# A change to a kernel

A Trainium2 kernel in raw Bass. Each change is traced through the code before it is run; then its result is given, and at the end why.

## The inputs

The reference program's inputs, by name, type and shape:

~~~text
x: float32 [16, 256, 256]
ctx_768: float32 [16, 256, 192]
L0_xattn_ln1_g: float32 [256]
L0_xattn_ln1_b: float32 [256]
L0_xattn_ln2_g: float32 [256]
L0_xattn_ln2_b: float32 [256]
L0_xattn_ln3_g: float32 [256]
L0_xattn_ln3_b: float32 [256]
L0_xattn_sa_wq: float32 [256, 1024]
L0_xattn_sa_wk: float32 [256, 1024]
L0_xattn_sa_wv: float32 [256, 1024]
L0_xattn_sa_wo: float32 [1024, 256]
L0_xattn_sa_bo: float32 [256]
L0_xattn_ca_wq: float32 [256, 1024]
L0_xattn_ca_wk: float32 [192, 1024]
L0_xattn_ca_wv: float32 [192, 1024]
L0_xattn_ca_wo: float32 [1024, 256]
L0_xattn_ca_bo: float32 [256]
L0_xattn_ff_w1: float32 [256, 2048]
L0_xattn_ff_b1: float32 [2048]
L0_xattn_ff_w2: float32 [1024, 256]
L0_xattn_ff_b2: float32 [256]
~~~

## The kernel

This version passes the check below. Parts that the changes do not touch are left out, as marked.

~~~python
from contextlib import ExitStack
import concourse.bass as bass
from concourse import mybir
F32 = mybir.dt.float32
F32R = mybir.dt.float32r
ACT = mybir.ActivationFunctionType
ALU = mybir.AluOpType
AX = mybir.AxisListType
P = 128
B, S, D = 16, 256, 256
DC = 192
H, DH = 16, 64
DA = H * DH
FF = 4 * D
KD = D // P
TT = S // P
PAIRS = H // 2
SLOTS = B * PAIRS
ATT = 2 * SLOTS
XW = TT * D
SCALE = float(DH) ** -0.5
EPS = 1e-5
CH = 1024
HC = CH // 2
NCH = 6
HALF = PAIRS // 2
# ... lines 27 to 29 left out
PIECES = ((0, 0), (1, 0), (2, 0), (0, 1), (1, 1), (0, 2), (1, 2), (2, 1), (2, 2), (0, 3), (1, 3), (2, 3))
QUARTERS = (2, 5, 6, 7)
OWN = (slice(0, 64), slice(64, 128))
OTHER = (slice(64, 128), slice(0, 64))
K1, Q1, K2 = range(3)
COPIES = 4
AHEAD = 3
def sequence(n):
    return n if n < B else (n - HOLD) % B
class Slot:
    def __init__(self, c, count, per=1):
        self.c, self.count, self.per = c, count, per
    def has(self, k):
        return 0 <= k < self.count
    def wait(self, eng, sem, k, unit=1, short=0):
# ... lines 45 to 47 left out
        seq = sequence(n) if self.per == 1 else 2 * n
# ... lines 49 to 53 left out
def block_kernel(nc, x, ctxt, ln1_g, ln1_b, ln2_g, ln2_b, ln3_g, ln3_b, sa_wq, sa_wk, sa_wv, sa_wo,
                 sa_bo, ca_wq, ca_wk, ca_wv, ca_wo, ca_bo, ff_w1, ff_b1, ff_w2, ff_b2, out):
    ctx = ExitStack()
    with ctx:
# ... lines 58 to 61 left out
        def sem(name):
            return ctx.enter_context(nc.semaphore(name))
        WA = sb("WA", [P, NCH, 2, CH], F32R)
        WB = sb("WB", [P, NCH, 2, CH], F32R)
        WO = sb("WO", [P, PAIRS, 2, D], F32R)
        XR = sb("XR", [P, HOLD * XW])
        QKS = sb("QKS", [P, 2, 4, S], F32R)
        HT = sb("HT", [P, 2, 2, KD, S], F32R)
        CT = sb("CT", [P, 2, 3, S], F32R)
        VR = sb("VR", [P, 2, TT, 2, 256], F32R)
        PT = sb("PT", [P, 2, 2 * TT * S])
        PH = sb("PH", [P, 2, 2 * TT * S], F32R)
        PL = sb("PL", [P, 2 * TT * S], F32R)
        RX = sb("RX", [P, 2, 2, 3, S], F32R)
        XN = sb("XN", [P, XW])
        HF = sb("HF", [P, XW])
        RB = sb("RB", [P, 2, S])
        VF = sb("VF", [P, S])
        ON = sb("ON", [P, 2, S])
        OT = sb("OT", [P, 2, TT * P], F32R)
        STG = sb("STG", [P, CH])
        IDN = sb("IDN", [P, P])
        BOUT = sb("BOUT", [P, D])
# ... lines 85 to 96 left out
        VB = pb("VB", [P, 512])
        S1 = pb("S1", [P, 2, 512])
        PTB = pb("PTB", [P, 2, 512])
        PVB = pb("PVB", [P, 512])
        WOP = pb("WOP", [P, 512])
        DS = nc.dram_tensor("denominators", (4, 32, P), F32, kind="Internal").ap()
        def near(n):
            return (XN if n % 2 else HF)[:, :]
# ... lines 105 to 107 left out
        def raw(n):
            if n < 4:
                t = PT[:, n // 2, n % 2 * HC:(n % 2 + 1) * HC]
            elif n < 6:
                t = STG[:, (n - 4) * HC:(n - 3) * HC]
            else:
                t = XR[:, (n - 4) * XW:(n - 3) * XW]
            return t.rearrange("p (k c) -> p k c", k=KD)
        def piece_cols(n):
            return slice(PIECES[n][1] * QW, (PIECES[n][1] + 1) * QW)
        def pieces_for(m, p):
            return PIECES.index((m, p // 2)) + 1
        d_x = [sem(f"d_x{n}") for n in range(HOLD)]
        d_sv = [sem(f"d_sv{n}") for n in range(HOLD)]
        d_g1 = sem("d_g1")
        d_sm = sem("d_sm")
# ... lines 124 to 129 stand in the diff
        d_fs = [sem(f"d_fs{n}") for n in range(2)]
        d_fl = [sem(f"d_fl{n}") for n in range(2)]
        d_dup = [sem(f"d_dup{n}") for n in range(2)]
        d_ds = [sem(f"d_ds{n}") for n in range(4)]
        d_rb = [sem(f"d_rb{n}") for n in range(2)]
        s_whi = sem("s_whi")
        s_wlo = sem("s_wlo")
        s_ph = sem("s_ph")
        s_sc = sem("s_sc")
        s_pw = sem("s_pw")
        s_oh = sem("s_oh")
        s_ow = sem("s_ow")
        s_id0 = sem("s_id0")
        s_id = sem("s_id")
        s_ini = sem("s_ini")
        s_ring = sem("s_ring")
        class Stages:
            def __init__(self):
                self.pe_qk = sem("pe_qk")
                self.pe_v = sem("pe_v")
                self.pe_s = sem("pe_s")
# ... lines 151 to 153 left out
                self.pe_h = sem("pe_h")
# ... lines 155 to 163 left out
                self.dve_vf = sem("dve_vf")
                self.dve_ad = sem("dve_ad")
                self.dve_lo = sem("dve_lo")
# ... lines 167 to 189 left out
                for k in range(KD):
                    for wp, ap in ((0, 0), (0, 1), (1, 0)):
                        yield self.W[:, w + k, wp, :], HT[:, par, ap, k, :]
            def kv_passes(self, w, par):
                if not self.cross:
                    yield from self.h_passes(w, par)
                    return
                for chunk, wp, tile in ((w, 0, 0), (w, 0, 2), (w, 1, 0), (w + 1, 0, 1), (w + 1, 1, 1)):
                    yield self.W[:, chunk, wp, :], CT[:, par, tile, :]
        attentions = (Attention(0, WA), Attention(1, WB))
        def pe_first_rows(e, k, bank):
            e.wait_ge(a.dve_xn, 1)
            for t in range(TT):
                last = e.transpose(bank[:, S + t * P:S + (t + 1) * P],
                                   XN[:, t * D + k * P:t * D + (k + 1) * P], IDN[:, :])
# ... lines 205 to 213 stand in the diff
                e.wait_ge(d_dup[c % 2], 16 * COPIES * (c // 2 + 1))
                sl.wait(e, a.act_exp, 2 * c)
                for i in range(2):
                    for qt in range(TT):
                        q = RX[:, c % 2, i, Q1, qt * P:(qt + 1) * P]
                        o = S1[:, i, qt * S:(qt + 1) * S]
                        e.matmul(o, q, RX[:, c % 2, i, K1, :], start=True, stop=False)
                        last = e.matmul(o, q, RX[:, c % 2, i, K2, :], start=False, stop=True)
                    last.then_inc(a.pe_s, 1)
        def pe_values(e, sl, v):
            n, p = divmod(v, PAIRS)
            t = v % 2
            sl.wait(e, a.dve_vf, v)
            if v == 0:
                e.wait_ge(a.act_hf, 2)
            if v < PAIRS and v % 2 == 0:
                e.wait_ge(s_wlo, pieces_for(2, v))
            passes = list(attentions[n // B].kv_passes(4, n % 2))
            for j, (w, act) in enumerate(passes):
                last = e.matmul(VB[:, 0:S], act[:, t * P:(t + 1) * P], w[:, (p - t) * P:(p - t + 2) * P],
                                start=j == 0, stop=j == len(passes) - 1)
            last.then_inc(a.pe_v, 1)
        def pe_slot(e, sl):
            c = sl.c
            if sl.has(c + AHEAD):
                k = c + AHEAD
                n, p = divmod(k, PAIRS)
                ph = attentions[n // B]
                if k < PAIRS and k % 2 == 0:
                    e.wait_ge(s_wlo, pieces_for(1, k))
                if k == SLOTS:
                    e.wait_ge(s_pw, QTR * NCH)
                if p == 0:
                    sl.wait(e, a.s_ht, 2 * (n + 1))
                    if ph.cross:
                        sl.wait(e, a.pl_ct, 2 * (n - B + 1))
                if k == AHEAD:
                    e.wait_ge(a.dve_lo, 1)
                if k > AHEAD:
                    e.wait_ge(a.dve_lo, k)
                for m, passes in enumerate((list(ph.kv_passes(2, n % 2)), list(ph.h_passes(0, n % 2)))):
                    for j, (w, act) in enumerate(passes):
                        last = e.matmul(qk_bank(k)[:, m * S:(m + 1) * S], w[:, p * P:(p + 1) * P], act,
                                        start=j == 0, stop=j == len(passes) - 1)
                last.then_inc(a.pe_qk, 1)
            if c >= 0 and sl.has(c + 1):
# ... lines 260 to 262 left out
            if sl.has(c - 4):
# ... lines 264 to 268 left out
                if s % SLOTS < PAIRS:
                    e.wait_ge(s_ow, PAIRS * (s // SLOTS) + p + 1)
                for t in range(TT):
                    for j, (op, wp) in enumerate(((0, 0), (0, 1), (1, 0))):
                        last = e.matmul(WOP[:, t * D:(t + 1) * D], OT[:, op, t * P:(t + 1) * P],
# ... lines 274 to 276 left out
            if sl.has(c - 1):
                s = c - 1
                sl.wait(e, a.act_exp, 2 * s + 2)
                for i in range(2):
                    sl.wait(e, a.dve_pl, 2 * s + i - 1)
                    for kt in range(TT):
                        for qt in range(TT):
                            q0 = (i * TT + qt) * S + kt * P
                            last = e.transpose(PTB[:, i, kt * S + qt * P:kt * S + (qt + 1) * P],
                                               PT[:, s % 2, q0:q0 + P], IDN[:, :])
                last.then_inc(a.pe_t, 1)
            if sl.has(c - 2):
# ... lines 289 to 293 left out
                for j, part in enumerate((PH[:, s % 2, :], PL[:, :])):
                    for i in range(2):
                        for kt in range(TT):
                            first = (i * TT + kt) * S
                            last = e.matmul(PVB[:, i * S:(i + 1) * S],
                                            VR[:, s // 2 % 2, kt, s % 2, i * P:(i + 1) * P],
                                            part[:, first:first + S],
                                            start=i == 0 and j == 0 and kt == 0,
                                            stop=j == 1 and kt == TT - 1, skip_group_check=True)
                last.then_inc(a.pe_pv, 1)
        def v_part(v, part):
            vr = VR[:, v // 2 % 2, v % 2, :, :]
            if part == 0:
                return vr.rearrange("p g (h d) -> p g h d", d=DH)[:, :, 0:4:3, :]
            return vr[:, :, DH:DH + P].rearrange("p g (h d) -> p g h d", d=DH)
        def act_first_rows(e, k, bank):
            e.wait_ge(a.pe_h, k + 1)
            e.activation(HF[:, k * S:(k + 1) * S], bank[:, S:2 * S], ACT.Identity,
                         bias=LNG[:, 0, 1, k:k + 1], scale=LNG[:, 0, 0, k:k + 1]).then_inc(a.act_hf, 1)
        def act_gain_bias(e, n, k):
            e.wait_ge(a.dve_th, n)
# ... lines 315 to 320 stand in the diff
                            src[:, q * P:(q + 1) * P].rearrange("(b j) f -> j b f", b=4)).then_inc(done, 16)
        def act_load_rows(e, n, *parts):
            e.wait_ge(d_hs, 16 * n)
            e.wait_ge(a.s_ht, 2 * n)
            if n >= B:
                e.wait_ge(a.pl_ct, 2 * (n - B + 1))
            load_turned(e, far(n), HS[0, :, :], d_hl, *parts)
        def act_load_ctx(e, n, *pieces):
            e.wait_ge(a.dve_th, n - 1)
            src = ctxt[sequence(n), :, :]
            for piece in pieces:
                k, part = divmod(piece, 4)
                col = k * P + (part - k * 2 * (part // 2)) * 32
                e.dma_start(near(n)[part * 32:(part + 1) * 32, k * S:(k + 1) * S].rearrange("j (g i) -> j g i", i=32),
                            src[:, col:col + 32].rearrange("(g j) i -> j g i", j=32)).then_inc(d_cx, 16)
        def act_slot(e, sl):
            c = sl.c
            seq, pair = divmod(c, PAIRS)
            prepares = c >= 0 and sl.has(PAIRS * (seq + 1))
            if sl.has(c - 3):
# ... lines 341 to 351 stand in the diff
            if pair in (3, 4, 5) and sl.has(PAIRS * (seq + 2)) and seq + 2 >= B:
                act_load_ctx(e, seq + 2, *((0,), (3,), (6, 7))[pair - 3])
            if sl.has(c):
                sl.wait(e, a.pe_t, c - 1)
                sl.wait(e, a.dve_rc, c - 1)
                for i in range(2):
                    sl.wait(e, a.dve_nm, 2 * c + i + 1)
                    for qt in range(TT):
                        j = i * TT + qt
                        last = e.activation(PT[:, c % 2, j * S:(j + 1) * S], S1[:, i, qt * S:(qt + 1) * S],
                                            ACT.Exp, bias=NM[:, j:j + 1], accum_out=DEN[:, c % 2, j:j + 1])
                    last.then_inc(a.act_exp, 1)
            if sl.has(c + AHEAD):
                k = c + AHEAD
                sl.wait(e, a.pe_qk, k + 1)
                if k > 1:
                    e.wait_ge(d_dup[k % 2], 16 * COPIES * (k // 2))
                e.activation(QKS[:, k % 2, 0:2, :], qk_bank(k)[:, :].rearrange("p (u s) -> p u s", u=2), ACT.Copy) \
                    .then_inc(a.act_hi, 1)
            if ATT - 8 <= c < ATT - 4:
                load_ffn_rows(e, 0, 2 * (c - ATT + 8) + 1)
            if c == ATT - 2:
                act_ffn_h(e, 0, 0)
                act_ffn_h(e, 0, 1)
            if sl.has(c - 1):
                s = c - 1
                sl.wait(e, a.pe_t, s + 1)
                sl.wait(e, a.pe_pv, s - 1)
# ... lines 380 to 386 stand in the diff
            for t in tiles or range(TT * sl.per):
                last = e.bn_stats(ST6[:, t, :], XR[:, sl.x_cols(n, t * D, D)])
                if t == TT * sl.per - 1:
                    last.then_inc(a.dve_st, 1)
        def dve_aggregate(e, sl, a, n):
            sl.wait(e, a.dve_st, n + 1)
            for t in range(TT * sl.per):
                last = e.bn_aggr(MV[:, t, :], ST6[:, t, :])
            last.then_inc(a.dve_mv, 1)
        def dve_normalize(e, sl, a, n, dest=None, tiles=()):
            sl.wait(e, a.pl_rs, n + 1)
            for t in tiles or range(TT * sl.per):
                rows = XR[:, sl.x_cols(n, t * D, D)]
                if dest is None:
                    to = XN[:, t * D:(t + 1) * D]
                else:
                    to = dest[t // TT].rearrange("p (a k t i) -> p t k a i", a=4, k=KD, t=TT)[:, t % TT]
                    rows = rows.rearrange("p (k a i) -> p k a i", a=4, k=KD)
                last = e.tensor_scalar(to, rows, MV[:, t, 0:1], RSTD[:, t:t + 1], ALU.subtract, ALU.mult)
                if sl.per == 2 and t % TT == TT - 1 or t == TT * sl.per - 1:
                    last.then_inc(a.dve_xn, 1)
        def dve_split_first(e, k):
            e.wait_ge(a.act_hf, k + 1)
            h = HF[:, k * S:(k + 1) * S]
# ... lines 411 to 413 left out
        def dve_turn_rows(e, n):
            e.wait_ge(d_hl, 64 * n)
            e.transpose(near(n).rearrange("p (g b j) -> p g b j", g=2 * TT, b=4),
                        far(n).rearrange("p (b g i) -> p g b i", b=4, g=2 * TT)).then_inc(a.dve_th, 1)
        def dve_turn_ctx(e, n):
            e.wait_ge(d_cx, 128 * (n - B + 1))
            e.wait_ge(a.s_ht, 2 * n)
            e.transpose(far(n), near(n)).then_inc(a.dve_tc, 1)
        def dve_await_x(e, sl, n):
            if n < B:
                e.wait_ge(d_x[n % HOLD], 16 * (n // HOLD + 1))
            elif n < B + HOLD:
                sl.wait(e, a.dve_xo, sequence(n) + 1)
            else:
                e.wait_ge(d_x[n % HOLD], 16 * 3)
        def dve_p_low(e, s, i):
            cols = slice(i * TT * S, (i + 1) * TT * S)
            e.tensor_tensor(PL[:, cols], PTB[:, i, :], PH[:, s % 2, cols].bitcast(F32),
                            ALU.subtract).then_inc(a.dve_pl, 1)
        def dve_slot(e, sl):
            c = sl.c
            seq, pair = divmod(c, PAIRS)
            prepares = c >= 0 and sl.has(PAIRS * (seq + 1))
            if sl.has(c):
                sl.wait(e, a.act_exp, 2 * c)
                for i in range(2):
                    sl.wait(e, a.pe_s, 2 * c + i + 1)
                    e.tensor_reduce(NM[:, i * TT:(i + 1) * TT], S1[:, i, :].rearrange("p (t s) -> p t s", t=TT),
# ... lines 442 to 447 stand in the diff
                s = c - 3
                sl.wait(e, a.act_lp, s + 1)
                for i in range(2):
                    on = ON[OWN[i], s % 2, :]
                    last = e.tensor_tensor(on, PVB[OWN[i], i * S:(i + 1) * S], on, ALU.add)
                last.then_inc(a.dve_ad, 1)
            if sl.has(c + 1):
                v = c + 1
                sl.wait(e, a.pe_v, v + 1)
                sl.wait(e, a.pl_v, v)
                e.tensor_copy(VF[:, :], VB[:, 0:S]).then_inc(a.dve_vf, 1)
            if sl.has(c):
                sl.wait(e, a.act_exp, 2 * c + 2)
                if c > 1:
                    e.wait_ge(d_ds[(c - 2) % 4], 16 * ((c - 2) // 4 + 1))
                e.reciprocal(RDEN[:, 0:4], DEN[:, c % 2, :]).then_inc(a.dve_rc, 1)
                sl.wait(e, a.dve_rc, c + 1)
                e.transpose(RDT[:, c % 2, :], RDEN[:, :]).then_inc(a.dve_rt, 1)
            if sl.has(c + AHEAD):
                k = c + AHEAD
                sl.wait(e, a.act_hi, k + 1)
                e.tensor_tensor(QKS[:, k % 2, 2:4, :], qk_bank(k)[:, :].rearrange("p (u s) -> p u s", u=2),
                                QKS[:, k % 2, 0:2, :].bitcast(F32), ALU.subtract).then_inc(a.dve_lo, 1)
            if prepares and pair == 2:
# ... lines 472 to 480 stand in the diff
                sl.wait(e, a.pe_pv, c - 1)
                dve_p_low(e, c - 1, 0)
            if pair == 3 and c > PAIRS:
                n = seq - 1
                sl.wait(e, a.pe_wo, PAIRS * seq)
                sl.wait(e, a.pl_xb, seq)
                cols = sl.x_cols(n)
                e.tensor_tensor(XR[:, cols], WOP[:, :], XR[:, cols], ALU.add).then_inc(a.dve_xo, 1)
            if pair == 4 and sl.has(PAIRS * (seq + 2)):
                dve_await_x(e, sl, seq + 2)
                dve_stats(e, sl, a, seq + 2)
            if pair == 5 and c > 0 and sl.has(PAIRS * (seq + 2)):
                dve_aggregate(e, sl, a, seq + 2)
        def pool_rstd(e, sl, a, n):
# ... lines 495 to 499 left out
        def pool_add_bias(e, sl, a, n, *tiles):
            sl.wait(e, a.dve_xn, (n + 1) * sl.per)
            for t in tiles or range(TT * sl.per):
                xt = XR[:, sl.x_cols(n, t * D, D)]
# ... lines 504 to 506 left out
        def pool_split_h(e, sl, n, k):
# ... lines 508 to 511 left out
            h = near(n)[:, k * S:(k + 1) * S]
            e.tensor_copy(HT[:, n % 2, 0, k, :], h).then_inc(a.s_hh, 1)
            sl.wait(e, a.s_hh, 2 * n + k + 1)
            e.tensor_tensor(HT[:, n % 2, 1, k, :], h, HT[:, n % 2, 0, k, :].bitcast(F32),
                            ALU.subtract).then_inc(a.s_ht, 1)
        def pool_split_ctx(e, sl, n, k):
            m, par = n - B, n % 2
            e.wait_ge(a.dve_tc, m + 1)
            sl.wait(e, a.pe_v, PAIRS * (n - 1))
            sl.wait(e, a.pe_qk, PAIRS * (n - 1))
            f = far(n)[:, k * S:(k + 1) * S]
            e.tensor_copy(CT[:, par, k, :], f).then_inc(a.pl_ch, 1)
            e.wait_ge(a.pl_ch, 2 * m + k + 1)
            if k == 0:
                e.tensor_tensor(CT[:, par, 2, :], f, CT[:, par, 0, :].bitcast(F32), ALU.subtract) \
                    .then_inc(a.pl_ct, 1)
            else:
                low = CT[64:128, par, 1, :]
# ... lines 530 to 540 stand in the diff
        def pool_split_w(e, W, n, load, quarter, done):
            cols = slice(quarter * CH // QTR, (quarter + 1) * CH // QTR)
            k = QTR * (done + n) + quarter
            e.wait_ge(d_wst, 32 * load)
            if done == 0 and n < KD:
                e.tensor_scalar(STG[:, cols], STG[:, cols], SCALE, None, ALU.mult).then_inc(s_sc, 1)
                e.wait_ge(s_sc, k + 1)
            e.tensor_copy(W[:, n, 0, cols], STG[:, cols]).then_inc(s_ph, 1)
            e.wait_ge(s_ph, k + 1)
            e.tensor_tensor(W[:, n, 1, cols], STG[:, cols], W[:, n, 0, cols].bitcast(F32),
                            ALU.subtract).then_inc(s_pw, 1)
# ... lines 552 to 575 stand in the diff
            prepares = c >= 0 and sl.has(PAIRS * (seq + 1))
            if sl.has(c):
                sl.wait(e, a.dve_vf, c + 1)
                sl.wait(e, a.pe_pv, c - c % 2 - 2)
                v = VF[:, :].rearrange("p (g h d) -> p g h d", g=2, d=DH)
                e.tensor_copy(v_part(c, 0), v).then_inc(a.pl_vh, 1)
                sl.wait(e, a.pl_vh, c + 1)
                e.tensor_tensor(v_part(c, 1), v, v_part(c, 0).bitcast(F32), ALU.subtract).then_inc(a.pl_v, 1)
            if pair == 7 and sl.has(PAIRS * (seq + 2)) and seq + 2 >= B:
                pool_split_ctx(e, sl, seq + 2, 0)
            if prepares:
                if pair == 0 and seq + 1 >= B:
                    pool_split_ctx(e, sl, seq + 1, 1)
                if pair in (3, 4):
                    pool_split_h(e, sl, seq + 1, pair - 3)
            pool_weights(e, c)
            if prepares and pair in (5, 6):
                if seq + 1 == B and pair == 5:
                    e.wait_ge(d_bo, 32)
                pool_add_bias(e, sl, a, seq + 1, pair - 5)
            if sl.has(c - 3):
# ... lines 597 to 599 left out
                e.tensor_tensor(ON[:, s % 2, :], ON[:, s % 2, :], RB[:, s % 2, :], ALU.mult).then_inc(a.pl_or, 1)
                sl.wait(e, a.pl_or, s + 1)
                sl.wait(e, a.pe_wo, s)
                e.tensor_copy(OT[:, 0, :], ON[:, s % 2, :]).then_inc(a.pl_oh, 1)
                sl.wait(e, a.pl_oh, s + 1)
                e.tensor_tensor(OT[:, 1, :], ON[:, s % 2, :], OT[:, 0, :].bitcast(F32),
                                ALU.subtract).then_inc(a.pl_o, 1)
            if pair == 5 and sl.has(PAIRS * (seq + 2)):
                pool_rstd(e, sl, a, seq + 2)
        NCK = B // 2
        FU = NCK * PAIRS
        CW = 2 * S
# ... lines 612 to 631 left out
        RXF = RX[:, :, :, :, :].rearrange("p r i u s -> p (r i u s)")
# ... lines 633 to 639 left out
        AG = (S1, PTB)
        OB = (QKB, VB)
        ROWS = (XN[:, :], HF[:, :])
        TURNED = (STG[:, 0:CW], STG[:, CW:2 * CW])
        def w1(k, part, col):
            return WA[:, 2 * k + col // CH, part, col % CH:col % CH + P]
        def w2(f, part):
            return WA[:, 4 + f // 4, part, (f % 4) * D:(f % 4 + 1) * D]
        def pe_ffn(e, sl):
            c = sl.c
            chunk, f = c // PAIRS, c % PAIRS
            if sl.has(c):
# ... lines 652 to 654 left out
                if c == 0:
                    e.wait_ge(s_pw, 2 * QTR * NCH)
                    e.wait_ge(a.act_exp, 2 * ATT)
                if c == 1:
                    e.wait_ge(a.dve_pl, 2 * ATT)
# ... lines 660 to 667 left out
            if sl.has(c - 1):
# ... lines 669 to 671 left out
                for t in range(2 * TT):
                    if f == 0 and t % 2 == 0:
                        sl.wait(e, fs.dve_xo, s, 1, PAIRS // 2 if t == 0 else 0)
                    for n, (hp, wp) in enumerate(((0, 0), (0, 1), (1, 0))):
                        last = e.matmul(OB[t // 2][:, (t % 2) * D:(t % 2 + 1) * D],
# ... lines 677 to 680 left out
        def load_ffn_rows(e, chunk, *parts):
            for part in parts:
# ... lines 683 to 686 left out
                else:
                    e.wait_ge(s_pw, 2 * QTR * NCH)
# ... lines 689 to 699 left out
        def act_ffn(e, sl):
            c = sl.c
            if sl.has(c):
# ... lines 703 to 705 left out
                if c == 0:
                    e.wait_ge(a.pe_t, ATT)
                e.activation(FG[:, c % 2, :], AG[c % 2][:, 1, :], ACT.Gelu,
                             bias=B1[:, PAIRS + f:PAIRS + f + 1]).then_inc(fs.act_g, 1)
            if c >= 0 and c % PAIRS == 6 and sl.has(c + PAIRS):
# ... lines 711 to 713 left out
        def dve_ffn_turn(e, chunk, h):
            e.wait_ge(d_fl[h], 64 * (chunk + 1))
            for k in range(KD):
                last = e.transpose(ROWS[k][:, h * S:(h + 1) * S].rearrange("p (t b j) -> p t b j", t=TT, b=4),
# ... lines 718 to 734 left out
        def dve_ffn(e, sl):
            c = sl.c
            chunk, f = c // PAIRS, c % PAIRS
            if c == 0:
                e.wait_ge(a.pe_t, ATT)
                e.wait_ge(a.pe_v, ATT)
                e.wait_ge(a.pe_qk, ATT)
            if sl.has(c):
# ... lines 743 to 754 left out
                sl.wait(e, fs.pl_xb, chunk)
                for h in range(2):
                    cols = sl.x_cols(chunk - 1, h * XW)
                    e.tensor_tensor(XR[:, cols], OB[h][:, :], XR[:, cols], ALU.add) \
                        .then_inc(fs.dve_xo, PAIRS // 2)
            if sl.has(PAIRS * (chunk + 1)):
                if f == 1:
                    if chunk + 1 >= NCK // 2:
                        for r in (2 * chunk + 2, 2 * chunk + 3):
                            e.wait_ge(d_x[r % HOLD], 16 * 4)
                    dve_stats(e, sl, fs, chunk + 1)
                    dve_aggregate(e, sl, fs, chunk + 1)
                if f == 2:
                    sl.wait(e, fs.s_ht, KD * (chunk + 1))
                    dve_normalize(e, sl, fs, chunk + 1, ROWS)
# ... lines 770 to 777 stand in the diff
                e.wait_ge(d_wA[n], 16)
                e.activation(WA[:, KD * m:KD * (m + 1), 0, piece_cols(n)], raw(n), ACT.Copy,
                             scale=SCALE if m == 0 else 1.0).then_inc(s_whi, 1)
        def dve_weights(e, *ns):
            for n in ns:
                m = PIECES[n][0]
                w = WA[:, KD * m:KD * (m + 1), :, piece_cols(n)]
                hi, low = w[:, :, 0, :].bitcast(F32), w[:, :, 1, :]
                e.wait_ge(s_whi, n + 1)
                if m == 0:
                    e.scalar_tensor_tensor(low, raw(n), SCALE, hi, ALU.mult, ALU.subtract).then_inc(s_wlo, 1)
                else:
                    e.tensor_tensor(low, raw(n), hi, ALU.subtract).then_inc(s_wlo, 1)
        def act_attention_slot(e, sl):
# ... lines 792 to 797 stand in the diff
            c = sl.c
            dve_slot(e, sl)
            if -AHEAD <= c < 3:
                dve_weights(e, *((4,), (5,), (), (7,), (8, 9), (10, 11))[c + AHEAD])
            if c == -2:
                dve_await_x(e, sl, 1)
                dve_stats(e, sl, a, 1)
                dve_aggregate(e, sl, a, 1)
            if c == ATT - 16:
                e.wait_ge(a.dve_xo, B + HOLD + 2)
                dve_stats(e, zero_ffn, fs, 0, 0, 1)
            if c == ATT - 15:
                dve_stats(e, zero_ffn, fs, 0, 2, 3)
            if c == ATT - 14:
                dve_aggregate(e, zero_ffn, fs, 0)
            if c == ATT - 11:
                e.wait_ge(a.s_ht, 4 * B)
                e.wait_ge(a.pl_ct, 2 * B)
                dve_normalize(e, zero_ffn, fs, 0, ROWS, (0, 1))
            if c == ATT - 10:
                dve_normalize(e, zero_ffn, fs, 0, ROWS, (2, 3))
            if ATT - 4 <= c < ATT - 2:
                dve_ffn_turn(e, 0, c - ATT + 4)
            if c == ATT - 1:
                dve_ffn_split(e, zero_ffn, 0)
        def pool_attention_slot(e, sl):
            pool_slot(e, sl)
            if sl.c == ATT - 13:
                pool_rstd(e, zero_ffn, fs, 0)
        def ffn(eng, slot, first=0):
            run_slots(first, FU + 1, FU, lambda sl: slot(eng, sl), per=2)
        zero, zero_ffn = Slot(0, ATT), Slot(0, FU, 2)
        block = ctx.enter_context(nc.Block())
        @block.sync
        def _(e):
            xv = x.rearrange("b (t p) d -> p b t d", p=P)
            ov = out.rearrange("b (t p) d -> p b t d", p=P)
            XV = XR[:, :].rearrange("p (b t d) -> p b t d", b=HOLD, t=TT)
            def load_gains(n, *gain_and_bias):
                for m, v in enumerate(gain_and_bias):
                    e.dma_start(LNG[:, n, m, :], v.rearrange("(k p) -> p k", p=P),
                                allow_slow_non_contiguous=True).then_inc(d_g1 if n == 0 else d_sm, 16)
            def load_x(src, b):
# ... lines 841 to 856 stand in the diff
                    e.dma_start(dst[part], rows).then_inc(d_wst, 16)
            def stage_rows(w):
                v = w.rearrange("(g p) n -> p g n", p=P)
                stage((v[0:P // 2], v[P // 2:P]), STG[:, :].rearrange("p (g n) -> p g n", n=D))
            def store_rows(n):
                e.wait_ge(a.dve_xn, n + 1)
                if n > 1:
                    e.wait_ge(d_hl, 64 * (n - 1))
                e.dma_start(HS[0, :, :], near(n)).then_inc(d_hs, 16)
            def store_ffn_rows(chunk, *hs):
                for h in hs:
                    e.wait_ge(fs.dve_xn, 2 * chunk + h + 1)
                    if chunk:
# ... lines 870 to 885 stand in the diff
                    e.wait_ge(d_rb[s % 2], 32 * ((s - 4) // 2 + 1))
                e.dma_start(DS[s % 4, :, :].rearrange("j (b r) -> b j r", b=4),
                            RDT[:, s % 2, :]).then_inc(d_ds[s % 4], 16)
            def spread_den(s):
# ... lines 890 to 895 stand in the diff
                        .then_inc(d_rb[s % 2], 16)
            def stage_cross(n):
                w, k = (ca_wq, ca_wk, ca_wv)[n // 2], n % 2
                if n % 2 == 0:
                    stage((w[0:P // 2, :], w[P // 2:P, :]))
                elif n == 1:
                    stage((w[P:P + P // 2, :], w[P + P // 2:2 * P, :]))
                else:
                    stage((w[P:DC, :], w[P:DC, :]))
            def stage_ffn(n):
                if n < 4:
                    w = ff_w1[n // 2 * P:(n // 2 + 1) * P, n % 2 * CH:(n % 2 + 1) * CH]
                    stage((w[0:P // 2, :], w[P // 2:P, :]))
                else:
                    stage_rows(ff_w2[(n - 4) * half:(n - 3) * half, :])
            def spill(c):
                seq, pair = divmod(c, PAIRS)
                n = seq - 1
                if n < 0 or n % B >= HOLD:
                    return
                b = sequence(n)
                if pair == 5:
                    e.wait_ge(a.dve_xo, n + 1)
                    save_x(b)
                if pair == 7:
                    e.wait_ge(d_sv[b % HOLD], 16 * (n // B + 1))
# ... lines 922 to 939 stand in the diff
                if c == PAIRS + 3:
                    load_gains(2, ln3_g, ln3_b)
                if c == PAIRS + 4:
                    e.dma_start(B1[:, :], ff_b1.rearrange("(k p) -> p k", p=P),
                                allow_slow_non_contiguous=True).then_inc(d_sm, 16)
                if pair == 0 and 1 <= seq <= NCH:
                    if seq == 1:
                        e.wait_ge(s_ow, PAIRS)
                    else:
                        e.wait_ge(s_pw, QTR * (seq - 1))
                    stage_cross(seq - 1)
                if c == PAIRS * (NCH + 1) + 1:
                    e.wait_ge(s_pw, QTR * NCH)
                    stage_rows(ca_wo[0:half, :])
                if c == SLOTS - PAIRS - 1:
                    e.wait_ge(a.pl_xb, B)
                    e.dma_start(BOUT[:, :], ca_bo.partition_broadcast(P)).then_inc(d_bo, 16)
                if c == SLOTS + 1:
                    e.wait_ge(s_ow, PAIRS + HALF)
                    stage_rows(ca_wo[half:, :])
                if pair == 0 and B + 1 <= seq <= B + NCH:
                    if seq == B + 1:
                        e.wait_ge(s_ow, 2 * PAIRS)
                    else:
                        e.wait_ge(s_pw, QTR * (NCH + seq - B - 1))
                    stage_ffn(seq - B - 1)
                if c == ATT - PAIRS:
                    e.wait_ge(a.pl_xb, 2 * B)
                    e.dma_start(BOUT[:, :], ff_b2.partition_broadcast(P)).then_inc(d_bo, 16)
# ... lines 969 to 975 stand in the diff
                if ATT - 8 <= c < ATT - 4:
                    load_ffn_rows(e, 0, 2 * (c - ATT + 8))
# ... lines 978 to 984 stand in the diff
                if chunk + 1 < NCK:
                    store_ffn_rows(chunk + 1, 0, 1)
                    load_ffn_rows(e, chunk + 1, *range(8))
                e.wait_ge(fs.dve_xo, PAIRS * (chunk + 1))
                for b in (2 * chunk, 2 * chunk + 1):
                    save_x(b)
                if chunk < NCK // 2:
                    for b in (2 * chunk, 2 * chunk + 1):
                        e.wait_ge(d_sv[b], 16 * 3)
                        load_x(ov, b + HOLD)
            for b in range(HOLD):
                e.wait_ge(d_sv[b], 16 * 4)
        @block.gpsimd
        def _(e):
            e.memset(IDN[:, :], 0.0).then_inc(s_id0, 1)
            e.memset(MHALF[:, :], -0.5).then_inc(s_ini, 1)
            e.wait_ge(s_id0, 1)
            e.affine_select(out=IDN[:, :], in_=IDN[:, :], compare_op=ALU.not_equal, fill=1.0, base=0,
                            pattern=[[-1, P]], channel_multiplier=1).then_inc(s_id, 1)
            e.wait_ge(s_ini, 1)
            pool_rstd(e, zero, a, 0)
            pool_rstd(e, zero, a, 1)
            run_slots(0, ATT + 3, ATT, lambda sl: pool_attention_slot(e, sl))
            e.wait_ge(d_bo, 48)
            pool_add_bias(e, zero_ffn, fs, 0)
            for chunk in range(1, NCK):
                pool_rstd(e, zero_ffn, fs, chunk)
                pool_ffn_split(e, chunk)
                pool_add_bias(e, zero_ffn, fs, chunk)
# ... lines 1014 to 1023 stand in the diff
                act_ffn(e, Slot(j, FU, 2))
            ffn(e, act_ffn, 2)
        @block.vector
        def _(e):
            for r in range(2):
                for i in range(2):
                    e.memset(RX[OTHER[i], r, i, K2, :].bitcast(F32), 0.0).then_inc(s_ring, 1)
            e.memset(RDEN[:, :], 1.0).then_inc(s_ring, 1)
            dve_await_x(e, zero, 0)
            dve_stats(e, zero, a, 0)
            dve_aggregate(e, zero, a, 0)
            dve_normalize(e, zero, a, 0)
            dve_weights(e, 0, 1)
            dve_split_first(e, 0)
            dve_split_first(e, 1)
            dve_weights(e, 2, 3)
            run_slots(-AHEAD, ATT + 1, ATT, lambda sl: dve_attention_slot(e, sl))
            for j in range(3):
                dve_slot(e, Slot(ATT + 1 + j, ATT))
                dve_ffn(e, Slot(j, FU, 2))
            e.wait_ge(a.dve_xo, 2 * B)
            ffn(e, dve_ffn, 3)
        @block.tensor
        def _(e):
            e.wait_ge(s_id, 1)
            pe_warm(e, 22)
            pe_first_rows(e, 0, VB)
            pe_first_rows(e, 1, PVB)
            pe_warm(e, 10)
            e.wait_ge(s_ring, 4)
            run_slots(-AHEAD, ATT, ATT, lambda sl: pe_attention_slot(e, sl))
            for j in range(4):
                pe_slot(e, Slot(ATT + j, ATT))
# ... lines 1057 to 1063 left out
def kernel(**inputs):
# ... lines 1065 to 1075 left out
    args.append(nc.dram_tensor("out_dram", (B, S, D), F32, kind="ExternalOutput").ap())
# ... lines 1077 to 1079 left out
~~~

## The check

Each version is built for the chip and then run in the instruction-level simulator with its race detector on. The run must end, and the outputs must be finite and agree with the reference within bounds. A version can fail by a data race, a semaphore race, a deadlock, NaN or inf, wrong values, a read of memory that it has not written, or a refusal by the build. The simulator fills memory that was never written with NaN and refuses most reads of bytes that still belong to an earlier tile.

## Change 1, to the kernel above

~~~diff
--- before.py
+++ after.py
@@ -124,6 +124,7 @@
         d_bo = sem("d_bo")
         d_wA = [sem(f"d_wA{n}") for n in range(2 * NCH)]
         d_wst = sem("d_wst")
+        d_wo = [sem(f"d_wo{n}") for n in range(2)]
         d_cx = sem("d_cx")
         d_hs = sem("d_hs")
         d_hl = sem("d_hl")
@@ -205,9 +206,9 @@
             last.then_inc(a.pe_h, 1)
         def qk_bank(k):
             return (PVB, WOP)[k - 1] if 1 <= k < AHEAD else QKB
-        def pe_warm(e, times):
+        def pe_warm(e, times, bank=WOP):
             for _ in range(times):
-                e.transpose(WOP[:, 0:P], IDN[:, :], IDN[:, :])
+                e.transpose(bank[:, S:S + P], IDN[:, :], IDN[:, :])
         def pe_scores(e, sl):
             c = sl.c
             if sl.has(c):
@@ -315,6 +316,16 @@
             h = near(n)[:, k * S:(k + 1) * S]
             e.activation(h, h, ACT.Identity, bias=LNG[:, n // B, 1, k:k + 1],
                          scale=LNG[:, n // B, 0, k:k + 1]).then_inc(a.act_hf, 1)
+        def copy_ring(e, k, *heads):
+            r, done = k % 2, d_dup[k % 2]
+            e.wait_ge(a.dve_lo, k + 1)
+            if k >= 2:
+                e.wait_ge(a.pe_s, 2 * (k - 1))
+            for i in heads:
+                e.dma_start(RX[OWN[i], r, i, :, :].bitcast(F32), QKS[OWN[i], r, 0:3, :].bitcast(F32)) \
+                    .then_inc(done, 16)
+                e.dma_start(RX[OTHER[i], r, i, K1:Q1 + 1, :].bitcast(F32), QKS[OWN[i], r, 0:4:3, :].bitcast(F32)) \
+                    .then_inc(done, 16)
         def load_turned(e, dst, src, done, *parts):
             for q in parts:
                 e.dma_start(dst[q * 32:(q + 1) * 32, :].rearrange("j (b f) -> j b f", b=4),
@@ -341,11 +352,13 @@
                 s = c - 3
                 sl.wait(e, a.pe_pv, s + 1)
                 sl.wait(e, a.pl_o, s - 1)
+                if s == 0:
+                    e.wait_ge(s_ow, HALF)
                 for i in range(2):
                     last = e.activation(ON[OWN[i], s % 2, :], PVB[OTHER[i], i * S:(i + 1) * S], ACT.Copy)
                 last.then_inc(a.act_lp, 1)
             if prepares:
-                if pair == 1:
+                if pair == 1 and seq:
                     act_load_rows(e, seq + 1, 0, 1)
                 if pair in (3, 4):
                     act_gain_bias(e, seq + 1, pair - 3)
@@ -380,7 +393,7 @@
                 e.activation(PH[:, s % 2, :], PTB[:, :, :].rearrange("p i n -> p (i n)"), ACT.Copy) \
                     .then_inc(a.act_ph, 1)
             if prepares and pair == 1:
-                act_load_rows(e, seq + 1, 2, 3)
+                act_load_rows(e, seq + 1, *(range(2, 4) if seq else range(4)))
             if pair in (3, 4) and sl.has(PAIRS * (seq + 2)) and seq + 2 >= B:
                 act_load_ctx(e, seq + 2, *((1, 2), (4, 5))[pair - 3])
         def dve_stats(e, sl, a, n, *tiles):
@@ -442,6 +455,8 @@
                                     AX.X, ALU.max, negate=True).then_inc(a.dve_nm, 1)
             if c == 0:
                 dve_weights(e, 6)
+                e.wait_ge(a.pe_h, 2)
+                dve_normalize(e, sl, a, 1, (near(1),))
             if sl.has(c - 2):
                 dve_p_low(e, c - 2, 1)
             if sl.has(c - 3):
@@ -472,9 +487,7 @@
                 dve_turn_rows(e, seq + 1)
             if pair == 6 and sl.has(PAIRS * (seq + 2)) and seq + 2 >= B:
                 dve_turn_ctx(e, seq + 2)
-            if pair == 7 and sl.has(PAIRS * (seq + 2)):
-                if c < 0:
-                    e.wait_ge(a.pe_h, 2)
+            if pair == 7 and c > 0 and sl.has(PAIRS * (seq + 2)):
                 dve_normalize(e, sl, a, seq + 2, (near(seq + 2),))
             if sl.has(c - 1):
                 sl.wait(e, a.act_ph, c)
@@ -530,11 +543,14 @@
                 e.tensor_tensor(low, f[64:128], low.bitcast(F32), ALU.subtract).then_inc(a.pl_ct, 1)
                 e.wait_ge(a.pl_ct, 2 * m + 2)
         def pool_split_wo(e, n, load, p):
-            e.wait_ge(d_wst, 32 * load)
+            if load:
+                e.wait_ge(d_wst, 32 * load)
+            else:
+                e.wait_ge(d_wo[p // 2], 16)
             k = PAIRS * n + p
             if n:
                 e.wait_ge(a.pe_wo, SLOTS - PAIRS + p + 1)
-            raw = STG[:, p % HALF * D:(p % HALF + 1) * D]
+            raw = STG[:, p % HALF * D:(p % HALF + 1) * D] if load else (RB, ON)[p // 2][:, p % 2, :]
             e.tensor_copy(WO[:, p, 0, :], raw).then_inc(s_oh, 1)
             e.wait_ge(s_oh, k + 1)
             e.tensor_tensor(WO[:, p, 1, :], raw, WO[:, p, 0, :].bitcast(F32), ALU.subtract).then_inc(s_ow, 1)
@@ -552,24 +568,24 @@
         def pool_weights(e, c):
             seq, pair = divmod(c, PAIRS)
             if 1 <= c <= 2:
-                pool_split_wo(e, 0, 1, 2 * c - 2)
-                pool_split_wo(e, 0, 1, 2 * c - 1)
+                pool_split_wo(e, 0, 0, 2 * c - 2)
+                pool_split_wo(e, 0, 0, 2 * c - 1)
             if HALF <= c < PAIRS:
-                pool_split_wo(e, 0, 2, c)
+                pool_split_wo(e, 0, 1, c)
             if c == 3:
                 e.wait_ge(d_bo, 16)
                 pool_add_bias(e, zero, a, 0)
             if pair in QUARTERS and 1 <= seq <= NCH:
-                pool_split_w(e, WB, seq - 1, 2 + seq, QUARTERS.index(pair), 0)
+                pool_split_w(e, WB, seq - 1, 1 + seq, QUARTERS.index(pair), 0)
             if SLOTS - HALF < c <= SLOTS:
-                pool_split_wo(e, 1, 3 + NCH, c - SLOTS + HALF - 1)
+                pool_split_wo(e, 1, 2 + NCH, c - SLOTS + HALF - 1)
             if SLOTS + 1 < c <= SLOTS + 1 + HALF:
-                pool_split_wo(e, 1, 4 + NCH, HALF + c - SLOTS - 2)
+                pool_split_wo(e, 1, 3 + NCH, HALF + c - SLOTS - 2)
             if pair in QUARTERS and B + 1 <= seq <= B + NCH:
                 if seq == B + 1 and pair == QUARTERS[0]:
                     e.wait_ge(a.pe_qk, SLOTS)
                     e.wait_ge(a.pe_v, SLOTS)
-                pool_split_w(e, WA, seq - B - 1, 4 + NCH + seq - B, QUARTERS.index(pair), NCH)
+                pool_split_w(e, WA, seq - B - 1, 3 + NCH + seq - B, QUARTERS.index(pair), NCH)
         def pool_slot(e, sl):
             c = sl.c
             seq, pair = divmod(c, PAIRS)
@@ -770,8 +786,18 @@
                 if f in (4, 5):
                     dve_ffn_turn(e, chunk + 1, f - 4)
         def pe_attention_slot(e, sl):
+            if sl.c == 0:
+                pe_warm(e, 10, PTB[:, 1, :])
             pe_scores(e, sl)
             pe_slot(e, sl)
+        def load_weights(e, *ns):
+            for n in ns:
+                w = (sa_wq, sa_wk, sa_wv)[PIECES[n][0]]
+                e.dma_start(raw(n), w.rearrange("(k p) c -> p k c", p=P)[:, :, piece_cols(n)]).then_inc(d_wA[n], 16)
+        def act_load_wo(e):
+            v = sa_wo.rearrange("(g p) n -> p g n", p=P)
+            e.dma_start(RB[:, :, :], v[:, 0:2, :]).then_inc(d_wo[0], 16)
+            e.dma_start(ON[:, :, :], v[:, 2:4, :]).then_inc(d_wo[1], 16)
         def act_weights(e, *ns):
             for n in ns:
                 m = PIECES[n][0]
@@ -792,6 +818,12 @@
             act_slot(e, sl)
             if -AHEAD <= sl.c < 3:
                 act_weights(e, *((4,), (5,), (6,), (7,), (8, 9), (10, 11))[sl.c + AHEAD])
+            if sl.c == -3:
+                copy_ring(e, 0, 1)
+            if sl.c == -2:
+                load_weights(e, 11)
+            if sl.c == -1:
+                act_load_wo(e)
             if sl.c == PAIRS * 2:
                 e.wait_ge(d_sm, 16 * 5)
         def dve_attention_slot(e, sl):
@@ -841,16 +873,11 @@
                 e.dma_start(XV[:, b % HOLD, :, :], src[:, b, :, :]).then_inc(d_x[b % HOLD], 16)
             def save_x(b):
                 e.dma_start(ov[:, b, :, :], XV[:, b % HOLD, :, :]).then_inc(d_sv[b % HOLD], 16)
-            def load_weights(*ns):
-                for n in ns:
-                    w = (sa_wq, sa_wk, sa_wv)[PIECES[n][0]]
-                    e.dma_start(raw(n), w.rearrange("(k p) c -> p k c", p=P)[:, :, piece_cols(n)]).then_inc(d_wA[n], 16)
             load_x(xv, 0)
-            load_weights(0, 1)
+            load_weights(e, 0, 1)
             load_gains(0, ln1_g, ln1_b)
-            load_weights(2, 3, 4)
+            load_weights(e, 2, 3, 4, 5)
             load_x(xv, 1)
-            load_weights(5)
             def stage(src, dst=STG[:, :]):
                 h = P // 2
                 for part, rows in ((slice(0, h), src[0]), (slice(h, P), src[1])):
@@ -870,16 +897,6 @@
                         e.wait_ge(d_fl[h], 64 * chunk)
                     e.dma_start(HS[1 + h, :, :], ROWS[h]).then_inc(d_fs[h], 16)
             half = DA // 2
-            def copy_ring(k):
-                r, done = k % 2, d_dup[k % 2]
-                e.wait_ge(a.dve_lo, k + 1)
-                if k >= 2:
-                    e.wait_ge(a.pe_s, 2 * (k - 1))
-                for i in range(2):
-                    e.dma_start(RX[OWN[i], r, i, :, :].bitcast(F32), QKS[OWN[i], r, 0:3, :].bitcast(F32)) \
-                        .then_inc(done, 16)
-                    e.dma_start(RX[OTHER[i], r, i, K1:Q1 + 1, :].bitcast(F32), QKS[OWN[i], r, 0:4:3, :].bitcast(F32)) \
-                        .then_inc(done, 16)
             def save_den(s):
                 e.wait_ge(a.dve_rt, s + 1)
                 if s >= 4:
@@ -890,6 +907,8 @@
                 e.wait_ge(d_ds[s % 4], 16 * (s // 4 + 1))
                 if s >= 2:
                     e.wait_ge(a.pl_or, s - 1)
+                else:
+                    e.wait_ge(s_ow, s + 1)
                 for i in range(2):
                     e.dma_start(RB[OWN[i], s % 2, :],
                                 DS[s % 4, TT * i:TT * (i + 1), :].rearrange("t p -> (t p)").partition_broadcast(P // 2)) \
@@ -922,18 +941,13 @@
                     load_x(xv if n < B else ov, (b + HOLD) % B)
             def weights(c):
                 seq, pair = divmod(c, PAIRS)
-                if -2 <= c <= 0:
-                    load_weights(2 * c + 10, 2 * c + 11)
-                if c == 0:
-                    e.wait_ge(s_wlo, NCH)
-                    stage_rows(sa_wo[0:half, :])
                 if c == 1:
                     e.dma_start(BOUT[:, :], sa_bo.partition_broadcast(P)).then_inc(d_bo, 16)
                 if 2 <= c < HOLD:
-                    e.wait_ge(s_wlo, 2 * NCH)
+                    e.wait_ge(s_wlo, c + 5)
                     load_x(xv, c)
                 if c == 3:
-                    e.wait_ge(s_ow, HALF)
+                    e.wait_ge(s_wlo, NCH)
                     stage_rows(sa_wo[half:, :])
                 if c == PAIRS + 2:
                     load_gains(1, ln2_g, ln2_b)
@@ -969,7 +983,7 @@
             for c in range(-AHEAD, ATT + 2):
                 if c >= 2:
                     spread_den(c - 2)
-                if c % PAIRS == 0 and 0 <= c < ATT - PAIRS:
+                if c % PAIRS == 0 and 0 < c < ATT - PAIRS:
                     store_rows(c // PAIRS + 1)
                 if c in (ATT - 10, ATT - 9):
                     store_ffn_rows(0, c - ATT + 10)
@@ -978,7 +992,13 @@
                 if 1 <= c <= ATT:
                     save_den(c - 1)
                 if 0 <= c - 1 + AHEAD < ATT and c - 1 >= -AHEAD:
-                    copy_ring(c - 1 + AHEAD)
+                    k = c - 1 + AHEAD
+                    if k == 0:
+                        copy_ring(e, k, 0)
+                    else:
+                        copy_ring(e, k, 0, 1)
+                if c == 0:
+                    store_rows(1)
                 weights(c)
                 spill(c)
             for chunk in range(NCK):
@@ -1014,10 +1034,12 @@
         @block.scalar
         def _(e):
             act_weights(e, 0, 1)
+            load_weights(e, 6, 7)
             e.wait_ge(d_g1, 16 * 2)
             act_first_rows(e, 0, VB)
             act_first_rows(e, 1, PVB)
             act_weights(e, 2, 3)
+            load_weights(e, 8, 9, 10)
             run_slots(-AHEAD, ATT + 1, ATT, lambda sl: act_attention_slot(e, sl))
             for j in range(2):
                 act_slot(e, Slot(ATT + 1 + j, ATT))
~~~

### Trace

1. Hunks in order.
- New semaphores `d_wo[0..1]`.
- `pe_warm`: takes a bank, writes columns 256:384.
- `copy_ring` becomes shared and takes heads (RX, QKS, `d_dup`).
- ACT waits `s_ow >= 4` before the first ON write.
- Row load of sequence 1: all four parts in the later call (`d_hl`).
- DVE normalize of sequence 1 moves from c=-1 to c=0 (XN, `dve_xn`).
- `pool_split_wo` with load 0 reads RB/ON under `d_wo`; `d_wst` load numbers fall by one.
- PE warms `PTB[:, 1, :]` at c=0.
- `load_weights` shared; `act_load_wo` fills RB, ON.
- SP loads pieces 0-5; its loads of 6-11 and its first `sa_wo` stage go.
- `spread_den` waits `s_ow` for s<2.
- `load_x(c)` waits `s_wlo >= c+5`; the c=3 stage waits `s_wlo >= 6`.
- `store_rows(1)` moves behind `copy_ring(2)`; SP copies only head 0 of ring 0.
- ACT loads pieces 6-11.

2. Is each piece loaded once? SP issues 0,1 then 2-5. ACT issues 6,7, then 8,9,10 before the slots, and 11 at c=-2. `act_weights` waits `d_wA[n] >= 16` for 6 at c=-1, 7 at c=0, 8,9 at c=1, 10,11 at c=2, each after its own load was issued. Pieces 6-11 land in XR slots 2-7, which nothing writes earlier. All twelve semaphores reach 16 from one DMA each.

3. Can `load_x(xv, c)` overwrite a piece still being read? Slot c is `raw(c+4)`. DVE order: 0,1,2,3, 4 (c=-3), 5 (c=-2), 6 and 7 (c=0), 8,9, 10,11, so piece n raises `s_wlo` to n+1. c=2: piece 6, wait 7. c=5: piece 9, wait 10. c=7: piece 11, wait 12. The ACT read lies behind `e.wait_ge(s_whi, n + 1)` on DVE, and the piece's DMA behind `d_wA[n]`. HOLD's value is left out; 12 is the full count and matches slot 7. The threshold c+5 is exact.

4. STG. The removed c=0 block carried `s_wlo >= NCH`; that wait now guards the c=3 stage, which overwrites pieces 4 and 5 (count 6). The dropped `s_ow >= HALF` guarded Pool reads of STG for p=0..3, which no longer touch STG. Stage count, 32 each: second half of `sa_wo` = load 1, read at c=4..7. `stage_cross` for seq 1..6 = loads 2..7 = `1 + seq`. `ca_wo` halves = 8 and 9 = `2 + NCH`, `3 + NCH`. FFN seq B+1 = 10 = `3 + NCH + 1`; the last, B+6, = 15. Every wait matches its stage, and seq 1's stage still waits `s_ow >= PAIRS`.

5. RB and ON as staging. `sa_wo` splits into groups of 128 rows by D=256 columns; `v[:, 0:2, :]` is [128,2,256] as is RB, since S = D. p=0,1 read `RB[:, 0]`, `RB[:, 1]` after `d_wo[0]`; p=2,3 read ON after `d_wo[1]`: groups 0..3, as the old first half gave. These are plain fp32 DMAs into SBUF from ACT, and Pool reads SBUF only. Later writers:
- `spread_den(0)` writes `RB[.., 0]` after `s_ow >= 1`; `spread_den(1)` writes `RB[.., 1]` after `s_ow >= 2`. `s_ow` rides on the last reader, the subtract, which follows the copy through `s_oh`.
- ACT writes ON at s=0 after `s_ow >= 4`; s=1 follows that wait in ACT's stream, and DVE's add follows `act_lp`.
The body of `far` is left out; `act_load_rows` writes it under its old waits. Both buffers are released before reuse.

6. Do the new `s_ow` waits form a cycle? SP at c=2 needs Pool c=1, which needs `dve_vf >= 2` from DVE c=0. That needs `pe_s >= 2`, `s_whi >= 7` (ACT c=-1), `pe_h >= 2`, `pl_rs >= 2`, `pe_v >= 2` and `pl_v >= 1` (Pool c=0), none of them from SP c>=2. ACT at c=3 needs Pool c=2, which needs `dve_vf >= 3` from DVE c=1, fed by ACT slots up to c=1. `d_wo` comes from ACT c=-1. Each printed wait points to an earlier slot.

7. Ring 0 from two queues. SP: 2 DMAs for head 0; ACT at c=-3: 2 for head 1; `d_dup[0]` totals 64 = `16 * COPIES`. PE waits 64 at c=0 and ACT waits 64 before rewriting `QKS[:, 0]` at k=2. The Trainium skill, "DMA: Bandwidth & Descriptors", warns that a shared semaphore can be filled by a later DMA's completions. The next increments come from `copy_ring(2)`, behind `pe_s >= 2`, itself behind PE's wait for 64, so only these four can make 64. ACT's DMA reads `QKS` slices 0:2 that ACT wrote; `dve_lo >= 1` follows `act_hi >= 1`, so that write is complete. ACT posts `act_hi` before blocking on `dve_lo`. Heads 0 and 1 write different `i` slices of RX, and the memset region `RX[OTHER[i], r, i, K2]` is touched by neither. The split holds.

8. Normalize of sequence 1. `near(1)` is XN, last read by PE's first transposes; `e.wait_ge(a.pe_h, 2)` moved with the call. It reads MV and RSTD behind `pl_rs >= 2`; the next `dve_aggregate` is at c=5. Its DVE neighbours are the piece-6 subtract (WA, XR slot 2) and the VF copy, sharing no bytes with it. The guard `c > 0` removes only c=-1; c=7 still normalizes sequence 2, so `dve_xn` counts 1, 2, 3 in order.

9. Row path of sequence 1. SP c=0: `copy_ring(2)`, then `store_rows(1)` waits `dve_xn >= 2`, `d_hs` goes to 16. The condition `0 < c` removes the old call, so the store happens once. ACT c=1 waits `d_hs >= 16` and `s_ht >= 2`, then issues parts 0..3, `d_hl` = 64, which `dve_turn_rows(1)` waits for at c=2. For seq >= 1 the split stays 0,1 then 2,3. SP's waits there are met by PE c=0 and DVE c=0, neither needing ACT c=1; the counts agree.

10. Warm-up writes. `WOP[:, 256:384]` is later overwritten by k=2's `start=True` matmuls. At c=0 PE writes `PTB[:, 1, 256:384]`, inside the 512 columns. The first readers of PTB are ACT at c=1 behind `pe_t >= 1` and DVE behind `act_ph`. The Trainium skill, "PSUM — Partial Sum Buffer", states that matmuls start and complete in program order, so the real transposes at c=1 land over the warm data and `pe_t` covers both. No other engine is in that bank at c=0.

11. Resources: two more semaphores and no new SBUF or PSUM tensor, too small a growth to sum.

12. Weighing. No step reached a fault. The riskiest new access is the staging of `sa_wo` in RB and ON, closed by `e.wait_ge(s_ow, s + 1)` in `spread_den` and `e.wait_ge(s_ow, HALF)` on ACT; next is the relaxed `e.wait_ge(s_wlo, c + 5)`, exact for each slot. The remaining doubt lies in the omitted bodies of `far` and `Slot.wait`. The version is expected to pass.

Verdict before the run: it passes the check (chance of passing: 85 in 100).

### Result

The version passed the check. It also gave the right result on a Trainium2 chip.

## Why change 1 passed

A near version failed with a data race:

~~~text
PsumBankConflict: PSUM bank conflict (core 0): DVE READ(VB) and the earlier PE WRITE(VB) both use PSUM bank 1, partitions 0-31, and nothing orders them: the earlier instruction is PE instruction #88 and engine DVE is only synchronized with PE instructions through #66.
Prior Instruction I-20896 :  PE Matmult out=[dt.float32@VB_set+256:[[512, 128], [1, 128]]] in=[dt.float32@IDN_set:[[128, 128], [1, 128]], dt.float32@IDN_set:[[128, 128], [1, 128]]] start_tensor_calc=True stop_tensor_calc=True is_transpose=True tile_size=(128, 128) tile_position=(0, 0) 
[cut]
~~~

From that version to this one:

~~~diff
--- before.py
+++ after.py
@@ -788,5 +788,5 @@
         def pe_attention_slot(e, sl):
             if sl.c == 0:
-                pe_warm(e, 10, VB)
+                pe_warm(e, 10, PTB[:, 1, :])
             pe_scores(e, sl)
             pe_slot(e, sl)
~~~

The most fragile addition is the ten warm transposes at c=0, which PE issues with no wait. They are safe only in a bank that no other engine is using. `pe_warm(e, 10, PTB[:, 1, :])` picks such a bank. PTB's first readers come at c=1, behind `sl.wait(e, a.pe_t, s + 1)` on ACT and `act_ph` on DVE, and `pe_t` is raised by later PE transposes.

The near version aimed them at VB. The message names the write: a transpose of IDN to `VB_set+256`, 128 columns. The DVE read is likely `e.tensor_copy(VF[:, :], VB[:, 0:S])` for v=0, which waits only for `pe_v >= 1`. The numbering fits if `pe_values` for v=0 (its call is left out) runs just before k=2's matmuls: 22+4+10+12+12+6 = 66, then 12+10 more gives 88.

The columns are disjoint, 0:256 against 256:384. The deciding rule, in the message and in the Trainium skill, "PSUM — Partial Sum Buffer", is that two engines may not use one bank and quadrant unordered, whatever the addresses. The passing kernel has the same copy, but there `pe_values` waits `sl.wait(e, a.dve_vf, v)` before writing VB again. The near version on a chip: not run.

The trace in hindsight. The forecast was right. Step 10 decided it: it checked PTB by bank and found its readers behind `pe_t` and `act_ph`. Step 12 ranked the RB/ON staging as riskiest, while the near version broke on the warm-up bank.

Step 6 is false in "Each printed wait points to an earlier slot": DVE at c=0 waits for `pe_s >= 2` from PE at c=0, the same slot. No cycle follows.

Step 3 assumed HOLD = 8, steps 5 and 9 rested on the left-out `far`, and steps 6 and 8 on the left-out part of `Slot.wait`. The passed check, a run that ended with no race and with right values, settles those doubts for the check; the chip run gave the right result.

To carry over. When a change adds dummy PE writes to PSUM with no wait, list every ACT and DVE access to that bank around that slot and find the semaphore that orders each one. Disjoint columns in one bank and quadrant do not make the pair safe.
